# A change to a kernel

A Trainium2 kernel in raw Bass. Each change is traced through the code before it is run; then its result is given, and at the end why.

## The inputs

From the reference program:

~~~python
kernel_name = 'mk_lm_tower_d1_tok_ids1024_r4_e93758'
~~~

The reference program's inputs, by name, type and shape:

~~~text
x: int32 [16, 1024]
L0_tok_weight: float32 [256, 50257]
L0_tok_bias: float32 [256]
L0_attn_w_qkv: float32 [768, 256]
L0_attn_b_qkv: float32 [768]
L0_attn_w_out: float32 [256, 256]
L0_attn_b_out: float32 [256]
L0_ffn_gate_w: float32 [16, 256]
L0_ffn_w1: float32 [16, 256, 512]
L0_ffn_w2: float32 [16, 512, 256]
~~~

## The kernel

This version passes the check below. Parts that the changes do not touch are left out, as marked.

~~~python
from contextlib import ExitStack
import concourse.bass as bass
from concourse import mybir
P = 128
F32 = mybir.dt.float32
F32R = mybir.dt.float32r
BF16 = mybir.dt.bfloat16
I32 = mybir.dt.int32
U32 = mybir.dt.uint32
ALU = mybir.AluOpType
ACT = mybir.ActivationFunctionType
AX = mybir.AxisListType
EPS = 1e-5
HEADS = 16
HD = 16
G = 4
HG = HEADS // G
C = 256
CC = C // P
N = 1024
NT = N // P
E_ = 16
F = 512
FC = F // P
STEPS = 2 * NT * 2
WIN = G * STEPS
LEAD = 42
PAIR = 2
HALF = P // PAIR
# ... lines 30 to 32 left out
K_TERMS = (0, 1, 0)
ROW = C + 2
TE = 5
# ... lines 36 to 38 left out
QK_AT = (0, 32, 64, 100)
# ... lines 40 to 49 left out
STAT1_AT = (22, 23, 32, 33, 34, 35, 36, 37, 38)
# ... lines 51 to 76 left out
SMALL = table_of_small_work()
def small_work(t):
    return SMALL.get(t)
def wait(eng, sem, value):
    if value > 0:
        eng.wait_ge(sem, value)
def attention_and_routing(nc, dram, NB, CAP):
    SLOTS = E_ * CAP
    SB = CAP // TE // P
    ctx = ExitStack()
    with ctx:
        def sb(name, shape, dt=F32):
            return ctx.enter_context(nc.sbuf_tensor(name, shape, dt))
        def sem(name):
            return ctx.enter_context(nc.semaphore(name))
        ident = sb("ident", [P, P])
        before_bf = sb("before_bf", [P, P], BF16)
        ones_bf = sb("ones_bf", [P, P], BF16)
# ... lines 95 to 98 left out
        wqk = sb("wqk", [P, CC, G, P])
        wv = sb("wv", [P, CC, C])
        wo = sb("wo", [P, CC, C])
        gw = sb("gw", [P, CC, 32])
        b_qk = sb("b_qk", [P, G])
# ... lines 104 to 106 left out
        b_tok = sb("b_tok", [P, C])
        tok = sb("tok", [P, NT], I32)
        emb = sb("emb", [P, NT, C])
        stat1 = sb("stat1", [P, NT, 6])
        mv1 = sb("mv1", [P, NT, 2])
        rstd1 = sb("rstd1", [P, NT])
        xn = sb("xn", [P, NT, C])
        xnT = sb("xnT", [P, CC, N])
        qk_full = sb("qk_full", [P, N])
        qk_part = [sb(f"qk_part{i}", [P, N], F32R) for i in range(2)]
        q_stack = [sb(f"q_stack{g}", [P, PAIR * N], F32R) for g in range(G)]
        k_stack = [sb(f"k_stack{g}", [P, PAIR * N], F32R) for g in range(G)]
# ... lines 119 to 121 left out
        max_part = sb("max_part", [P, 2 * PAIR, 2, PAIR * NT], F32R)
        max_rows = sb("max_rows", [2 * HG * NT, P])
        probs = [sb(f"probs{i}", [P, HG, 512]) for i in range(2)]
        oT = sb("oT", [P, 2, 512])
        rsum = sb("rsum", [P, 2, 4 * HG])
        o_n = sb("o_n", [P, NT, C])
        turned = sb("turned", [P, CC, N])
        base = sb("base", [P, NT, C])
        h2 = sb("h2", [P, NT, C])
# ... lines 131 to 133 left out
        xn2 = sb("xn2", [P, NT, ROW])
        gate_t = sb("gate_t", [P, 2 * P])
        gate_e = sb("gate_e", [P, NT, E_])
        gate_p = sb("gate_p", [P, NT, E_])
# ... lines 138 to 142 left out
        hot = [sb(f"hot{k}", [P, NT, E_]) for k in range(2)]
        hot_bf = sb("hot_bf", [P, NT, E_], BF16)
        carry_bf = sb("carry_bf", [P, E_], BF16)
        hot_sum = sb("hot_sum", [P, E_])
        picked = [sb(f"picked{k}", [P, NT, E_]) for k in range(2)]
        rank = sb("rank", [P, NT, 2])
# ... lines 149 to 151 left out
        var1_sb = sb("var1_sb", [P, NT])
        var2_sb = sb("var2_sb", [P, NT])
        s2_ps = ctx.enter_context(nc.psum_tensor("s2_ps", [P, 3, 512], F32))
        s1_ps = ctx.enter_context(nc.psum_tensor("s1_ps", [P, 3, 512], F32))
        o_ps = ctx.enter_context(nc.psum_tensor("o_ps", [P, 512], F32))
        m_ps = ctx.enter_context(nc.psum_tensor("m_ps", [P, 512], F32))
        consts = sem("consts")
# ... lines 159 to 165 stand in the diff
        rstd1_s = sem("rstd1_s")
        xn_s = sem("xn_s")
        x_turn = sem("x_turn")
        xT_s = sem("xT_s")
        qk_s = sem("qk_s")
        qk_fulls = sem("qk_fulls")
        qk_out = sem("qk_out")
        split_s = sem("split_s")
        stack_in = [sem(f"stack_in{g}") for g in range(G)]
# ... lines 175 to 180 left out
        max_turn = sem("max_turn")
        max_rows_s = sem("max_rows_s")
# ... lines 183 to 186 left out
        oT_s = sem("oT_s")
        o_turn = sem("o_turn")
        rsum_s = sem("rsum_s")
        on_s = sem("on_s")
        on_turn = sem("on_turn")
# ... lines 192 to 198 left out
        h2_s = sem("h2_s")
# ... lines 200 to 204 left out
        x2_turn = sem("x2_turn")
        x2T_s = sem("x2T_s")
        gate_mm = sem("gate_mm")
        gate_t_s = sem("gate_t_s")
# ... lines 209 to 221 left out
        BLOCKS = E_ * TE
        CONSTS = 11 + G
        def taken(work, w):
            name, lu, part = work
            u, b = w * G + lu, w + lu // G
            return {
                "o_turn": (on_s, u * 2 + part + 1), "qk": (qk_out, u * 2 + part // 2 + 1), "v": (v_s, u * 2 + part + 1),
                "max_turn": (max_rows_s, u + 1), "on_turn": (onT_s, b * 4 + part + 1), "out": (h2_s, b * NT + part + 1),
                "x_turn": (xT_s, b * 4 + part + 1), "x2_turn": (x2T_s, b * 4 + part + 1), "gate": (gate_s if part else gate_t_s, b + 1),
                "rank": (picked_s, b * 2 + 2),
            }[name]
        def windows(window):
            for w in range(-1, NB + 1):
# ... lines 235 to 240 stand in the diff
                for dst, src in ((wqk, dram["wqk"]), (wv, dram["wv"]), (wo, dram["wo"]), (gw, dram["gw"]), (b_qk, dram["b_qk"]), (b_v, dram["b_v"])):
                    sp.dma_start(dst.ap(), src).then_inc(loads, 16)
                for dst, src in ((b_tok, dram["b_tok"]), (b_o, dram["b_o"])):
                    sp.dma_start(dst[:, :], src.rearrange("(a n) -> a n", a=1).broadcast_to((P, C))).then_inc(loads, 16)
                def window(w, flags):
                    prv, cur, nxt = flags
# ... lines 247 to 253 stand in the diff
                            if at == 0:
                                sp.wait_ge(consts, CONSTS)
                                sp.dma_start(dram["spare"], empty[:, :, 0:C]).then_inc(zeroed, 16)
                            if at % 5 in (1, 3) and at // 5 * 2 + at % 5 // 2 < BLOCKS:
# ... lines 258 to 265 stand in the diff
                                for r in range(PAIR):
# ... lines 267 to 274 stand in the diff
                                sp.dma_start(q_stack[(g + 1) % G][HALF * r + KQ:HALF * r + KS, :].bitcast(F32),
                                             max_rows[32 * r:32 * r + 32, :]).then_inc(max_in[(g + 1) % G], 16)
                        if t == OUT_AT[-1] + 2 and prv:
                            wait(sp, h2_s, w * NT)
                            sp.dma_start(dram["out"][w - 1], h2[:, :, :]).then_inc(h2_st, 16)
                windows(window)
                wait(sp, h2_st, 16 * NB)
            @block.gpsimd
            def _(pool):
                pool.memset(ident[:, :], 0.0).then_inc(consts, 1)
                pool.memset(ones_bf[:, :], 1.0).then_inc(consts, 1)
                pool.memset(minus_half[:, :], -0.5).then_inc(consts, 1)
                pool.memset(empty[:, :, :], 0.0).then_inc(consts, 1)
                pool.memset(carry_bf[:, :], 0.0).then_inc(consts, 1)
                pool.iota(expert_iota[:, :], pattern=[[1, E_]], base=0, channel_multiplier=0,
# ... lines 290 to 292 left out
                pool.memset(max_part[:, :, :, :].bitcast(F32), 0.0).then_inc(consts, 1)
                pool.wait_ge(consts, 8)
                pool.iota(empty[:, :, C], pattern=[[P, SB]], base=NB * N, channel_multiplier=1,
# ... lines 296 to 300 left out
                for g in range(G):
                    pool.memset(v_sb[:, g, :, :, HD:32], 0.0).then_inc(v_init, 1)
# ... lines 303 to 307 left out
                def spread(mv, var, rstd, stat_done, var_done, rstd_done, b):
                    wait(pool, stat_done, b * (2 * NT) + 2 * NT)
                    pool.tensor_scalar(var, mv[:, :, 1], EPS, None, ALU.add).then_inc(var_done, 1)
# ... lines 311 to 313 left out
                def normalise(src, mv, rstd, dst, out_done, n):
                    pool.tensor_scalar(dst[:, n, 0:C], src[:, n, :], mv[:, n, 0:1], rstd[:, n:n + 1],
                                       ALU.subtract, ALU.mult).then_inc(out_done, 1)
                def parts_of_maxima(u):
                    pool.wait_ge(row_max_s, u + 1)
                    wait(pool, max_turn, u)
                    by_row = row_max[:, :].rearrange("p (r j) -> p r j", r=PAIR)
                    pool.tensor_copy(max_part[:, 0:PAIR, 0, :], by_row).then_inc(parts_s, 1)
                    pool.wait_ge(parts_s, u * 2 + 1)
                    pool.tensor_tensor(max_part[:, 0:PAIR, 1, :], by_row, max_part[:, 0:PAIR, 0, :].bitcast(F32), ALU.subtract).then_inc(parts_s, 1)
                def window(w, flags):
                    prv, cur, nxt = flags
                    for t in range(WIN):
                        g, o = t // STEPS, t % STEPS
                        if t - QK_AT[g] in (4, 8) and here(flags, g + 2):
                            half, u = (t - QK_AT[g]) // 4 - 1, w * G + g + 2
                            cols = slice(512 * half, 512 * half + 512)
                            wait(pool, qk_fulls, u * 2 + half + 1)
                            wait(pool, qk_out, u * 2 + half + 1)
                            pool.tensor_tensor(qk_part[1][:, cols], qk_full[:, cols], qk_part[0][:, cols].bitcast(F32), ALU.subtract).then_inc(split_s, 1)
                        if t in GATHER_AT and nxt:
                            n = GATHER_AT.index(t)
                            if n == 0:
# ... lines 337 to 347 stand in the diff
                            wait(pool, base_s, w + 1)
                            pool.tensor_copy(h2[:, :, :], base[:, :, :]).then_inc(held_s, 1)
                        if t == BASE_AT and nxt:
# ... lines 351 to 357 stand in the diff
                            wait(pool, x_turn, (w + 1) * 4)
                            spread(mv1, var1_sb[:, :], rstd1, stats1, var1, rstd1_s, w + 1)
                        if t in LN1_ROWS_AT and nxt and cur:
                            normalise(emb, mv1, rstd1, xn, xn_s, LN1_ROWS_AT.index(t))
                        if t == LN2_AT and prv:
                            wait(pool, x2_turn, (w - 1) * 4)
                            wait(pool, sent, (w - 1) * 16 * 2 * NT)
                            spread(mv2, var2_sb[:, :], rstd2, stats2, var2, rstd2_s, w - 1)
                        if t in LN2_ROWS_AT and prv and cur:
                            normalise(h2, mv2, rstd2, xn2, xn2_s, LN2_ROWS_AT.index(t))
                        if (t + LEAD) % STEPS == 1 and here(flags, (t + LEAD) // STEPS - 1):
                            parts_of_maxima(w * G + (t + LEAD) // STEPS - 1)
                        for k in range(2):
                            n = t - SEND_AT[k]
                            if not prv or not 0 <= n < NT:
# ... lines 373 to 376 left out
                            elif n == 0:
                                wait(pool, sent, (w * 2 - 1) * (16 * NT))
                                pool.tensor_copy(xn2[:, :, C + 1], weight2[:, :, 1]).then_inc(second_s, 1)
                                wait(pool, second_s, w)
                            for n in range(n, n + 1 if t < WIN - 1 else NT):
                                pool.indirect_dma_start(dram["slots"], bass.IndirectOffsetOnAxis(ap=slot_at[:, n, k:k + 1], axis=0),
                                                        xn2[:, n, :], None, bounds_check=SLOTS - 1, oob_is_err=False).then_inc(sent, 16)
# ... lines 384 to 386 left out
                wait(pool, sent, NB * 16 * 2 * NT)
            @block.scalar
            def _(act):
                def empty_small(t, w, flags):
                    work = small_work(t - 1)
                    if work is None or not here(flags, work[1]):
                        return
# ... lines 394 to 399 stand in the diff
                        half = part // 2
# ... lines 401 to 419 stand in the diff
                            "on_turn": (on_turn, onT_s, turned, gate_mm, b),
                            "x2_turn": (x2_turn, x2T_s, turned, out_mm, b * NT + NT),
                        }[name]
# ... lines 423 to 439 stand in the diff
                    for t in range(WIN):
                        g, o = t // STEPS, t % STEPS
                        for at, lu, nh in ((O_AT[0], g, 0), (O_AT[1], g - 1, 1)):
                            if o == at and here(flags, lu):
                                u = w * G + lu
                                act.wait_ge(av_s, u * NT * 2 + nh * NT + NT)
# ... lines 446 to 451 stand in the diff
                                wait(act, av_s, w * (WIN // 2) + t // 2 - 1)
                            for i in range(2):
                                act.wait_ge(s2_s, (w * WIN + t) * 2 + i + 1)
                                act.activation(probs[(t // 2) % 2][:, 2 * hp + i, :], s2_ps[:, ((w * WIN + t) * 2 + i) % RING, :], ACT.Exp,
                                               scale=HD ** -0.5).then_inc(exp_s, 1)
                act.wait_ge(loads, 16 * LOADS)
                windows(window)
            @block.vector
            def _(dve):
                def then(ins, s, value):
                    ins.then_inc(s, 1)
                    dve.wait_ge(s, value)
                def statistics(src, stat, mv, stat_done, b, n):
                    if n < NT:
                        dve.bn_stats(stat[:, n, :], src[:, n, :]).then_inc(stat_done, 1)
                    if n > 0:
                        wait(dve, stat_done, b * (2 * NT) + max(2 * n - 2, 1))
                        dve.bn_aggr(mv[:, n - 1, :], stat[:, n - 1, :]).then_inc(stat_done, 1)
                def normalise(src, mv, rstd, dst, rstd_done, out_done, b):
# ... lines 471 to 474 left out
                def choose_experts(b, at):
# ... lines 476 to 481 left out
                    elif at in (1, 2):
                        wait(dve, route, k + 2)
                        for n in range(4 * at - 4, 4 * at):
                            dve.max(top8[:, n, :], gate_p[:, n, :]).then_inc(route, 1)
                    elif at in (3, 4):
                        wait(dve, route, k + 2 + NT)
                        for n in range(4 * at - 12, 4 * at - 8):
                            dve.max_index(top8_at[:, n, :], top8[:, n, :], gate_p[:, n, :]).then_inc(route, 1)
                    elif at == 5:
                        dve.wait_ge(route, k2)
                        then(dve.tensor_tensor(gsum[:, :], top8[:, :, 0], top8[:, :, 1], ALU.add), route, k2 + 1)
                        then(dve.tensor_scalar(gsum[:, :], gsum[:, :], 1e-6, None, ALU.add), route, k2 + 2)
                        then(dve.reciprocal(gsum[:, :], gsum[:, :]), route, k2 + 3)
                        dve.tensor_tensor(weight2[:, :, :], top8[:, :, 0:2], gsum[:, :].unsqueeze(2).broadcast_to((P, NT, 2)),
                                          ALU.mult).then_inc(route, 1)
                        dve.tensor_copy(sel[:, :, :], top8_at[:, :, 0:2]).then_inc(route, 1)
                    elif at in (6, 7):
                        dve.wait_ge(route, k2 + 5)
                        dve.tensor_tensor(hot[at - 6][:, :, :], expert_iota[:, :].unsqueeze(1).broadcast_to((P, NT, E_)),
                                          sel[:, :, at - 6:at - 5].broadcast_to((P, NT, E_)), ALU.is_equal).then_inc(route, 1)
                    elif at == 8:
# ... lines 503 to 513 stand in the diff
                        dve.wait_ge(picked_s, b * 2 + 2)
                        for i in range(2):
                            dve.tensor_reduce(rank[:, :, i], picked[i][:, :, :], AX.X, ALU.add).then_inc(route2, 1)
                        dve.tensor_reduce(hot_sum[:, :], hot_bf[:, :, :].rearrange("p n e -> p e n"), AX.X, ALU.add).then_inc(route2, 1)
                    elif at == 2:
                        dve.wait_ge(route2, k + 3)
                        dve.tensor_tensor(carry_bf[:, :], carry_bf[:, :], hot_sum[:, :], ALU.add).then_inc(route2, 1)
                        dve.tensor_scalar(valid[:, :, :], rank[:, :, :], float(CAP), None, ALU.is_lt).then_inc(route2, 1)
                        dve.scalar_tensor_tensor(slot[:, :, :], sel[:, :, :], float(CAP), rank[:, :, :], ALU.mult, ALU.add).then_inc(route2, 1)
                    elif at == 3:
                        dve.wait_ge(route2, k + 6)
                        then(dve.scalar_tensor_tensor(slot[:, :, :], slot[:, :, :], float(SLOTS), valid[:, :, :], ALU.subtract, ALU.mult), route2, k + 7)
                        wait(dve, sent, b * 16 * 2 * NT)
                        dve.tensor_scalar(slot_at[:, :, :], slot[:, :, :], float(SLOTS), None, ALU.add).then_inc(slots_s, 1)
                        dve.tensor_copy(xn2[:, :, C], token[:, :]).then_inc(slots_s, 1)
                        dve.tensor_copy(xn2[:, :, C + 1], weight2[:, :, 0]).then_inc(slots_s, 1)
                    elif at == 4:
                        dve.wait_ge(slots_s, b * 3 + 3)
                        dve.tensor_scalar(token[:, :], token[:, :], float(N), None, ALU.add).then_inc(route2, 1)
                        dve.wait_ge(route2, k + 8)
                def empty_small(t, w, flags):
                    work = small_work(t - 1)
                    if work is None or not here(flags, work[1]):
# ... lines 537 to 545 stand in the diff
                            wait(dve, on_turn, b * 4)
                        dst = o_n[:, 4 * part:4 * part + 4, 64 * gb:64 * gb + 64].rearrange("p n (h d) -> p n h d", h=HG)
                        dve.tensor_tensor(dst, heads[:, :, :, 0:HD], sums.unsqueeze(3).broadcast_to((P, 4, HG, HD)), ALU.mult).then_inc(on_s, 1)
# ... lines 549 to 557 stand in the diff
                        g, o = t // STEPS, t % STEPS
                        ahead = t + LEAD
                        lu, step = ahead // STEPS, ahead % STEPS
                        empty_small(t, w, flags)
                        if here(flags, lu):
                            u = w * G + lu
                            for i in range(2):
                                dve.wait_ge(s1_s, u * 64 + step * 2 + i + 1)
                                at = S1_ROWS[i] * (PAIR * NT) + step // 2
                                dve.tensor_reduce(half_max[u % 2][:, at, step % 2:step % 2 + 1], s1_ps[:, (u * SC + step * 2 + i) % RING, :], AX.X, ALU.max).then_inc(s1_max, 1)
                        if step == 0 and here(flags, lu - 1):
                            u = w * G + lu - 1
                            dve.wait_ge(s1_max, (u + 1) * SC)
                            wait(dve, parts_s, u * 2)
                            dve.tensor_reduce(row_max[:, :], half_max[u % 2][:, :, :], AX.X, ALU.max).then_inc(row_max_s, 1)
                        if prv and (t - 3 in OUT_AT or t == OUT_AT[-1] + 4):
                            n = OUT_AT.index(t - 3) if t - 3 in OUT_AT else NT
                            wait(dve, h2_s, (w - 1) * NT + min(n + 1, NT))
                            if n == 0:
# ... lines 577 to 592 stand in the diff
                            normalise(h2, mv2, rstd2, xn2, rstd2_s, xn2_s, w - 1)
                        if GATE_AT[1] + 1 < t <= GATE_AT[1] + 10 and prv:
# ... lines 595 to 603 stand in the diff
                dve.wait_ge(b_mm, 1)
                dve.tensor_tensor(b_o[:, :], m_ps[:, 0:C], b_o[:, :], ALU.add).then_inc(b_o_s, 1)
# ... lines 606 to 630 stand in the diff
                    elif name == "v":
# ... lines 632 to 657 stand in the diff
                        if part == 0:
# ... lines 659 to 684 stand in the diff
                        g, o = t // STEPS, t % STEPS
                        nh, mt, hp = o // 16, (o % 16) // 2, o % 2
                        if here(flags, lu) and step == 0:
                            pe.wait_ge(stack_in[lu % G], (w + lu // G + 1) * 192)
                        if cur and o == 0:
                            pe.wait_ge(max_in[g], (w + 1) * 16 * PAIR)
                        def scores_for_max(i):
                            u, gb, r = w * G + lu, lu % G, S1_ROWS[i]
                            at, pair, n = HALF * r, step // (2 * NT), step // 2 % NT
                            cols = pair * N + step % 2 * 512
                            block = u * SC + 2 * step + i
                            wait(pe, s1_max, block - RING + 1)
                            pe.matmul(s1_ps[:, block % RING, :], q_stack[gb][at:at + KQ, pair * N + n * P:pair * N + n * P + P],
                                      k_stack[gb][at:at + KQ, cols:cols + 512], start=True, stop=True).then_inc(s1_s, 1)
                        def scores_less_max(r):
                            at, cols = HALF * r, hp * N + nh * 512
                            block = (w * WIN + t) * 2 + r
                            wait(pe, exp_s, block - RING + 1)
                            pe.matmul(s2_ps[:, block % RING, :], k_stack[g][at:at + KS, hp * N + mt * P:hp * N + mt * P + P],
                                      q_stack[g][at:at + KS, cols:cols + 512], start=True, stop=True).then_inc(s2_s, 1)
                        if cur:
# ... lines 706 to 709 left out
                        if cur:
                            scores_less_max(1)
                        work = small_work(t // 2 * 2)
                        lp = t // 2 - 1
                        halves = cur and not (work is not None and here(flags, work[1])) and 0 < lp % NT < NT - 1
                        if (t % 2 == 1 or halves) and (cur if lp >= 0 else prv):
                            q = w * (WIN // 2) + lp
                            g, mt = (lp // 16) % G, lp % NT
                            cols = slice(256 * (t % 2), 256 * (t % 2) + 256) if halves else slice(0, 512)
# ... lines 719 to 721 left out
                            if mt == 0:
                                wait(pe, oT_s, w * (2 * G) + lp // NT)
                            for hh in range(HG):
                                last = pe.matmul(o_ps[32 * hh:32 * hh + 32, cols], v_sb[:, g, mt, hh, :], probs[lp % 2][:, hh, cols],
                                                 start=(mt == 0), stop=(mt == NT - 1))
                            if t % 2 == 1:
                                last.then_inc(av_s, 1)
# ... lines 729 to 740 stand in the diff
                    last = pe.matmul(m_ps[:, 0:C], b_v_wide[:, c, :], wo[:, c, :], start=(c == 0), stop=(c == CC - 1))
                last.then_inc(b_mm, 1)
                pe.wait_ge(b_o_s, 1)
                windows(window)
def experts(nc, dram, CAP):
    ST = CAP // TE
    SB = ST // P
    YB = (SB + 1) // 2
    PAIRS = E_ // 2
    NI = E_ * TE
# ... lines 751 to 754 left out
    with ctx:
        def sb(name, shape, dt=F32):
            return ctx.enter_context(nc.sbuf_tensor(name, shape, dt))
        def sem(name):
            return ctx.enter_context(nc.semaphore(name))
        ident = sb("x_ident", [P, P])
        w1_raw = sb("w1_raw", [P, CC, F])
# ... lines 762 to 764 left out
        rows = [sb(f"rows{i}", [P, SB, ROW]) for i in range(2)]
# ... lines 766 to 771 left out
        turn_ps = ctx.enter_context(nc.psum_tensor("turn_ps", [P, CC, 512], F32))
        hid_ps = ctx.enter_context(nc.psum_tensor("hid_ps", [P, FC, 512], F32))
        y_ps = ctx.enter_context(nc.psum_tensor("y_ps", [P, 2, 512], F32))
# ... lines 775 to 793 left out
        with nc.Block() as block:
# ... lines 795 to 896 left out
            def _(pe):
                def turn(i, par, nth):
                    pe.wait_ge(rows_in[par], nth * 16)
                    wait(pe, rowsT_lo, i)
                    for c in range(CC):
                        for n in range(SB):
                            last = pe.transpose(turn_ps[:, c, n * P:(n + 1) * P], rows[par][:, n, c * P:(c + 1) * P], ident[:, :])
                    last.then_inc(turn_mm, 1)
                def first_product(i, par, e_par):
                    pe.wait_ge(rowsT_lo, i + 1)
                    for f in range(FC):
                        wait(pe, gelu_s, (i - 1) * (2 * FC) + 2 * f + 2)
                        terms = [(c, a, b) for c in range(CC) for a, b in PARTS]
                        for c, a, b in terms:
                            last = pe.matmul(hid_ps[:, f, 0:ST], w1[e_par][a][:, c, f * P:(f + 1) * P], rowsT[par][b][:, c, :],
                                             start=((c, a, b) == terms[0]), stop=((c, a, b) == terms[-1]))
                        last.then_inc(hid_mm, 1)
                def second_product(i, par, e_par, w_parts):
                    pe.wait_ge(hid_lo, i * FC + FC)
                    pe.wait_ge(w_lo, w_parts)
                    for q in range(YB):
                        wait(pe, y_s, (i - 1) * YB + q + 1)
                        for n in range(2 * q, min(2 * q + 2, SB)):
                            terms = [(f, a, b) for f in range(FC) for a, b in PARTS]
                            for f, a, b in terms:
                                last = pe.matmul(y_ps[:, q, (n % 2) * C:(n % 2) * C + C], hid[par][a][:, f, n * P:(n + 1) * P],
                                                 w2[e_par][b][:, f, :], start=((f, a, b) == terms[0]), stop=((f, a, b) == terms[-1]))
                        last.then_inc(y_mm, 1)
                def body(j, first, last):
                    for k in range(2 * TE):
# ... lines 927 to 930 left out
                        if not (last and k == 2 * TE - 1):
                            nth = j * TE + (k + 1) // 2 + 1
# ... lines 933 to 939 left out
def lm_tower(nc, a, NB):
    CAP = int(1.25 * NB * N * 2 / E_)
    SLOTS = E_ * CAP
    ST = CAP // TE
# ... lines 944 to 990 left out
~~~

## The check

Each version is built for the chip and then run in the instruction-level simulator with its race detector on. The run must end, and the outputs must be finite and agree with the reference within bounds. A version can fail by a data race, a semaphore race, a deadlock, NaN or inf, wrong values, a read of memory that it has not written, or a refusal by the build. The simulator fills memory that was never written with NaN and refuses most reads of bytes that still belong to an earlier tile. The race detector takes semaphore waits and drains, with what follows from them, as order. Queue order serves between TensorE's matmuls and transposes, except in the row-tile case below; on another engine it does not order a compute instruction's write after an earlier compute instruction's read, whatever the distance. It also counts as data races, when nothing orders them, two engines on one PSUM bank and 32-partition quadrant, reads included; two matmuls from different row tiles of one tiling mode into one bank and quadrant; and two Pool instructions in which different Q7 cores both read or both write the same 16 partitions, the cores being counted from each operand's start partition. A wait on an engine's compute instruction covers its earlier compute instructions. Most reads of SBUF or PSUM bytes last written under another tensor's name are refused, padding included.

## Change 1, to the kernel above

~~~diff
--- before.py
+++ after.py
@@ -159,7 +159,7 @@
         ones_s = sem("ones_s")
         loads = sem("loads")
         tok_in = sem("tok_in")
-        emb_in = sem("emb_in")
+        emb_in = [sem(f"emb_in{n}") for n in range(NT)]
         emb_b = sem("emb_b")
         stats1 = sem("stats1")
         var1 = sem("var1")
@@ -235,6 +235,18 @@
                 window(w, (w >= 1, 0 <= w < NB, w + 1 < NB))
         def here(flags, lu):
             return flags[lu // G + 1]
+        def numbers(w):
+            flags, k, nth = (w >= 1, 0 <= w < NB, w + 1 < NB), -1, {}
+            for t in sorted(SMALL):
+                name, lu, part = SMALL[t]
+                if here(flags, lu):
+                    k += not (name == "qk" and part % 2 == 1)
+                    nth[t] = k
+            return nth
+        ENDS = {w: numbers(w) for w in (-1, NB)}
+        def bank(w, t):
+            k = ENDS[w][t] % 4 if w in ENDS else 0
+            return m_ps[:, :] if k == 0 else s2_ps[:, k - 1, :]
         with nc.Block() as block:
             @block.sync
             def _(sp):
@@ -247,7 +259,8 @@
                     for t in range(WIN):
                         g, o = t // STEPS, t % STEPS
                         if t == 0 and nxt:
-                            wait(sp, emb_in, (w + 1) * 16 * NT)
+                            for n in range(NT):
+                                wait(sp, emb_in[n], (w + 1) * 16)
                             sp.dma_start(tok[:, :], dram["tok"][w + 1]).then_inc(tok_in, 16)
                         if 0 <= w < 2:
                             at = w * WIN + t
@@ -258,8 +271,8 @@
                                 sp.dma_start(dram["slots_t"][at // 5 * 2 + at % 5 // 2], empty[:, :, :]).then_inc(zeroed, 16)
                         if t == QK_AT[g] + 8 and here(flags, g + 2):
                             u, gb, b = w * G + g + 2, (g + 2) % G, w + (g + 2) // G
-                            if w < 0:
-                                sp.wait_ge(ones_s, PAIR * G)
+                            if u < G:
+                                sp.wait_ge(ones_s, PAIR * (u + 1))
                             wait(sp, split_s, u * 2 + 2)
                             wait(sp, s2_s, (u - G + 1) * SC)
                             for n in range(3):
@@ -267,8 +280,9 @@
                                     rows, frm = slice(HALF * r + n * HD, HALF * r + (n + 1) * HD), 32 * r
                                     sp.dma_start(q_stack[gb][rows, :].bitcast(F32),
                                                  qk_part[Q_TERMS[n]][frm:frm + 32, :].bitcast(F32)).then_inc(stack_in[gb], 16)
-                                    sp.dma_start(k_stack[gb][rows, :].bitcast(F32),
-                                                 qk_part[K_TERMS[n]][HALF + frm:HALF + frm + 32, :].bitcast(F32)).then_inc(stack_in[gb], 16)
+                                    if w >= 0:
+                                        sp.dma_start(k_stack[gb][rows, :].bitcast(F32),
+                                                     qk_part[K_TERMS[n]][HALF + frm:HALF + frm + 32, :].bitcast(F32)).then_inc(stack_in[gb], 16)
                         if o == MAX_AT + 1 and here(flags, g + 1):
                             wait(sp, max_rows_s, w * G + g + 2)
                             for r in range(PAIR):
@@ -337,11 +351,12 @@
                                 wait(pool, tok_in, (w + 1) * 16 + 16)
                                 wait(pool, base_s, w + 1)
                             pool.indirect_dma_start(emb[:, n, :], None, dram["table"],
-                                                    bass.IndirectOffsetOnAxis(ap=tok[:, n:n + 1], axis=0)).then_inc(emb_in, 16)
+                                                    bass.IndirectOffsetOnAxis(ap=tok[:, n:n + 1], axis=0)).then_inc(emb_in[n], 16)
                         if t == EMB_AT and nxt and cur:
-                            wait(pool, emb_in, (w + 2) * 16 * NT)
+                            for n in range(NT):
+                                wait(pool, emb_in[n], (w + 2) * 16)
                             pool.tensor_tensor(emb[:, :, :], emb[:, :, :], b_tok[:, :].unsqueeze(1).broadcast_to((P, NT, C)),
-                                               ALU.add).then_inc(emb_b, 1)
+                                               ALU.add).then_inc(emb_b, NT)
                         if t == HOLD_AT and cur:
                             wait(pool, h2_st, w * 16)
                             wait(pool, xn2_s, w * NT)
@@ -351,7 +366,7 @@
                             if w < 0:
                                 pool.wait_ge(b_o_s, 1)
                             wait(pool, held_s, w + 1)
-                            wait(pool, emb_b, w + 2)
+                            wait(pool, emb_b, (w + 2) * NT)
                             pool.tensor_tensor(base[:, :, :], emb[:, :, :], b_o[:, :].unsqueeze(1).broadcast_to((P, NT, C)),
                                                ALU.add).then_inc(base_s, 1)
                         if t == LN1_AT and nxt:
@@ -394,6 +409,7 @@
                     name, lu, part = work
                     u, b, gb = w * G + lu, w + lu // G, lu % G
                     b_before, g_before = w + (lu - 1) // G, (lu - 1) % G
+                    ps = bank(w, t - 1)
                     if name == "qk":
                         if part % 2 == 0:
                             return
@@ -401,19 +417,19 @@
                         cols = slice(512 * half, 512 * half + 512)
                         act.wait_ge(qk_s, u * 2 + half + 1)
                         wait(act, split_s, (u - 1) * 2 + half + 1)
-                        act.activation(qk_full[:, cols], m_ps[:, :], ACT.Identity, bias=b_qk[:, gb:gb + 1]).then_inc(qk_fulls, 1)
+                        act.activation(qk_full[:, cols], ps[:, :], ACT.Identity, bias=b_qk[:, gb:gb + 1]).then_inc(qk_fulls, 1)
                         wait(act, stack_in[g_before], (b_before + 1) * 192)
-                        act.activation(qk_part[0][:, cols], m_ps[:, :], ACT.Identity, bias=b_qk[:, gb:gb + 1]).then_inc(qk_out, 1)
+                        act.activation(qk_part[0][:, cols], ps[:, :], ACT.Identity, bias=b_qk[:, gb:gb + 1]).then_inc(qk_out, 1)
                     elif name == "v":
                         act.wait_ge(v_turn, u * 2 + part + 1)
                         wait(act, av_s, (u + 2 - G) * 2 * NT)
                         act.activation(v_sb[:, gb:gb + 2, 2 * part:2 * part + 2, :, 0:HD].rearrange("p g n h d -> p g (n h) d"),
-                                       m_ps[:, 0:C].rearrange("p (n h g d) -> p g (n h) d", n=2, g=2, h=HG),
+                                       ps[:, 0:C].rearrange("p (n h g d) -> p g (n h) d", n=2, g=2, h=HG),
                                        ACT.Copy).then_inc(v_s, 1)
                     elif name == "max_turn":
                         act.wait_ge(max_turn, u + 1)
                         wait(act, max_in[g_before], (b_before + 1) * 16 * PAIR)
-                        act.activation(max_rows[:, :], m_ps[0:2 * HG * NT, 0:P], ACT.Copy).then_inc(max_rows_s, 1)
+                        act.activation(max_rows[:, :], ps[0:2 * HG * NT, 0:P], ACT.Copy).then_inc(max_rows_s, 1)
                     elif name in ("x_turn", "on_turn", "x2_turn"):
                         came, went, dst, free, n = {
                             "x_turn": (x_turn, xT_s, xnT, v_turn, b * NT),
@@ -423,17 +439,17 @@
                         act.wait_ge(came, b * 4 + part + 1)
                         wait(act, free, n)
                         act.activation(dst[:, :, 2 * P * part:2 * P * part + 2 * P],
-                                       m_ps[:, :].rearrange("p (c n) -> p c n", c=CC), ACT.Copy).then_inc(went, 1)
+                                       ps[:, :].rearrange("p (c n) -> p c n", c=CC), ACT.Copy).then_inc(went, 1)
                     elif name == "gate":
                         if part == 0:
                             act.wait_ge(gate_mm, b + 1)
                             wait(act, gate_turn, b)
-                            act.activation(gate_t[:, :], m_ps[:, 0:2 * P], ACT.Copy).then_inc(gate_t_s, 1)
+                            act.activation(gate_t[:, :], ps[:, 0:2 * P], ACT.Copy).then_inc(gate_t_s, 1)
                         else:
                             act.wait_ge(gate_turn, b + 1)
                             wait(act, route, b * ROUTE1)
                             act.activation(gate_e[:, :, :].rearrange("p (i n) e -> p i n e", n=2),
-                                           m_ps[:, 0:2 * P].rearrange("p (n i e) -> p i n e", n=2, i=4)[:, :, :, 0:E_], ACT.Exp,
+                                           ps[:, 0:2 * P].rearrange("p (n i e) -> p i n e", n=2, i=4)[:, :, :, 0:E_], ACT.Exp,
                                            scale=-1.0).then_inc(gate_s, 1)
                 def window(w, flags):
                     prv, cur, nxt = flags
@@ -446,6 +462,15 @@
                                 wait(act, o_turn, (u - 1) * 2 + nh + 1)
                                 act.activation(oT[:, nh, :], o_ps[:, :], ACT.Copy).then_inc(oT_s, 1)
                         empty_small(t, w, flags)
+                        if w < 0 and t == QK_AT[g] + 8 and here(flags, g + 2):
+                            u = w * G + g + 2
+                            act.wait_ge(ones_s, PAIR * (u + 1))
+                            act.wait_ge(split_s, u * 2 + 2)
+                            for n in range(3):
+                                for r in range(PAIR):
+                                    rows, frm = slice(HALF * r + n * HD, HALF * r + (n + 1) * HD), HALF + 32 * r
+                                    act.dma_start(k_stack[u][rows, :].bitcast(F32),
+                                                  qk_part[K_TERMS[n]][frm:frm + 32, :].bitcast(F32)).then_inc(stack_in[u], 16)
                         if cur:
                             hp = t % 2
                             if hp == 0:
@@ -503,11 +528,11 @@
                         dve.wait_ge(route, k2 + 7)
                         wait(dve, rank_mm, b)
                         dve.tensor_tensor(hot_bf[:, :, :], hot[0][:, :, :], hot[1][:, :, :], ALU.add).then_inc(route, 1)
-                def give_slots(b, at):
+                def give_slots(b, at, ps=None):
                     k = b * ROUTE2
                     if at == 0:
                         dve.wait_ge(rank_mm, b + 1)
-                        ranks = m_ps[:, 0:NT * E_].rearrange("p (n e) -> p n e", n=NT)
+                        ranks = ps[:, 0:NT * E_].rearrange("p (n e) -> p n e", n=NT)
                         for i in range(2):
                             dve.tensor_tensor(picked[i][:, :, :], ranks, hot[i][:, :, :], ALU.mult).then_inc(picked_s, 1)
                     elif at == 1:
@@ -537,9 +562,10 @@
                         return
                     name, lu, part = work
                     u, b, gb = w * G + lu, w + lu // G, lu % G
+                    ps = bank(w, t - 1)
                     if name == "o_turn":
                         dve.wait_ge(o_turn, u * 2 + part + 1)
-                        heads = m_ps[:, :].rearrange("p (n h d) -> p n h d", n=4, h=HG)
+                        heads = ps[:, :].rearrange("p (n h d) -> p n h d", n=4, h=HG)
                         sums = rsum[:, part, :].rearrange("p (n h) -> p n h", n=4)
                         then(dve.reciprocal(sums, heads[:, :, :, HD]), rsum_s, u * 2 + part + 1)
                         if gb == 0:
@@ -549,9 +575,9 @@
                     elif name == "out":
                         dve.wait_ge(out_mm, b * NT + part + 1)
                         dve.wait_ge(held_s, b + 1)
-                        dve.tensor_tensor(h2[:, part, :], m_ps[:, 0:C], h2[:, part, :], ALU.add).then_inc(h2_s, 1)
+                        dve.tensor_tensor(h2[:, part, :], ps[:, 0:C], h2[:, part, :], ALU.add).then_inc(h2_s, 1)
                     elif name == "rank":
-                        give_slots(b, 0)
+                        give_slots(b, 0, ps)
                 def window(w, flags):
                     prv, cur, nxt = flags
                     for t in range(WIN):
@@ -577,16 +603,20 @@
                                 wait(dve, xn2_s, (w - 1) * NT)
                             statistics(h2, stat2, mv2, stats2, w - 1, n)
                         if t == EMB_AT and nxt and not cur:
-                            dve.wait_ge(emb_in, (w + 2) * 16 * NT)
-                            dve.tensor_tensor(emb[:, :, :], emb[:, :, :], b_tok[:, :].unsqueeze(1).broadcast_to((P, NT, C)),
-                                              ALU.add).then_inc(emb_b, 1)
-                        if t in STAT1_AT and nxt:
-                            dve.wait_ge(emb_b, w + 2)
+                            for n in range(NT):
+                                dve.wait_ge(emb_in[n], 16)
+                                then(dve.tensor_tensor(emb[:, n, :], emb[:, n, :], b_tok[:, :], ALU.add), emb_b, n + 1)
+                                statistics(emb, stat1, mv1, stats1, 0, n)
+                            statistics(emb, stat1, mv1, stats1, 0, NT)
+                        if t in STAT1_AT and nxt and cur:
+                            dve.wait_ge(emb_b, (w + 2) * NT)
                             if t == STAT1_AT[0]:
                                 wait(dve, xn_s, (w + 1) * NT)
                             statistics(emb, stat1, mv1, stats1, w + 1, STAT1_AT.index(t))
                         if not cur and nxt and t == LN1_AT:
                             normalise(emb, mv1, rstd1, xn, rstd1_s, xn_s, w + 1)
+                            for n in range(1, G):
+                                ones(n)
                         if not cur and prv and t == LN2_AT:
                             dve.wait_ge(x2_turn, (w - 1) * 4)
                             dve.wait_ge(sent, (w - 1) * (16 * 2 * NT))
@@ -595,9 +625,10 @@
                             choose_experts(w - 1, t - GATE_AT[1] - 2)
                         if RANK_AT + 1 < t <= RANK_AT + 5 and prv:
                             give_slots(w - 1, t - RANK_AT - 1)
-                for g in range(G):
+                def ones(g):
                     for r in range(PAIR):
                         dve.memset(k_stack[g][HALF * r + 32:HALF * r + HALF, :].bitcast(F32), -1.0).then_inc(ones_s, 1)
+                ones(0)
                 dve.wait_ge(consts, CONSTS)
                 dve.wait_ge(loads, 16 * LOADS)
                 dve.tensor_copy(b_v_wide[:, :, :], b_v[:, :].unsqueeze(2).broadcast_to((P, CC, P))).then_inc(b_wide_s, 1)
@@ -606,25 +637,25 @@
                 windows(window)
             @block.tensor
             def _(pe):
-                def turn4(src, part, done):
+                def turn4(ps, src, part, done):
                     for c in range(CC):
                         for n in range(2):
-                            last = pe.transpose(m_ps[:, (2 * c + n) * P:(2 * c + n + 1) * P],
+                            last = pe.transpose(ps[:, (2 * c + n) * P:(2 * c + n + 1) * P],
                                                 src[:, 2 * part + n, c * P:(c + 1) * P], ident[:, :])
                     last.then_inc(done, 1)
-                def do_small(work, w):
+                def do_small(work, w, ps):
                     name, lu, part = work
                     u, b, gb = w * G + lu, w + lu // G, lu % G
                     if name == "o_turn":
                         pe.wait_ge(oT_s, u * 2 + part + 1)
                         for n in range(4):
-                            last = pe.transpose(m_ps[:, n * P:(n + 1) * P], oT[:, part, n * P:(n + 1) * P], ident[:, :])
+                            last = pe.transpose(ps[:, n * P:(n + 1) * P], oT[:, part, n * P:(n + 1) * P], ident[:, :])
                         last.then_inc(o_turn, 1)
                     elif name == "qk":
                         half, c = part // 2, part % 2
                         if c == 0:
                             pe.wait_ge(xT_s, b * 4 + 2 * half + 2)
-                        last = pe.matmul(m_ps[:, :], wqk[:, c, gb, :], xnT[:, c, 512 * half:512 * half + 512],
+                        last = pe.matmul(ps[:, :], wqk[:, c, gb, :], xnT[:, c, 512 * half:512 * half + 512],
                                          start=(c == 0), stop=(c == CC - 1))
                         if c == CC - 1:
                             last.then_inc(qk_s, 1)
@@ -632,26 +663,26 @@
                         for n in range(2):
                             at = P * (2 * part + n)
                             for c in range(CC):
-                                last = pe.matmul(m_ps[:, P * n:P * n + P], xnT[:, c, at:at + P], wv[:, c, 64 * gb:64 * gb + P],
+                                last = pe.matmul(ps[:, P * n:P * n + P], xnT[:, c, at:at + P], wv[:, c, 64 * gb:64 * gb + P],
                                                  start=(c == 0), stop=(c == CC - 1))
                         last.then_inc(v_turn, 1)
                     elif name == "max_turn":
                         pe.wait_ge(parts_s, u * 2 + 2)
-                        pe.transpose(m_ps[:, 0:P], max_part[:, :, :, :].rearrange("p r a n -> p (r a n)").bitcast(F32),
+                        pe.transpose(ps[:, 0:P], max_part[:, :, :, :].rearrange("p r a n -> p (r a n)").bitcast(F32),
                                      ident[:, :]).then_inc(max_turn, 1)
                     elif name == "on_turn":
                         pe.wait_ge(on_s, b * G * 2 + G * 2)
-                        turn4(o_n, part, on_turn)
+                        turn4(ps, o_n, part, on_turn)
                     elif name == "x_turn":
                         pe.wait_ge(xn_s, b * NT + 2 * part + 2)
-                        turn4(xn, part, x_turn)
+                        turn4(ps, xn, part, x_turn)
                     elif name == "x2_turn":
                         pe.wait_ge(xn2_s, b * NT + 2 * part + 2)
-                        turn4(xn2, part, x2_turn)
+                        turn4(ps, xn2, part, x2_turn)
                     elif name == "out":
                         pe.wait_ge(onT_s, b * 4 + part // 2 + 1)
                         for c in range(CC):
-                            last = pe.matmul(m_ps[:, 0:C], turned[:, c, part * P:part * P + P], wo[:, c, :],
+                            last = pe.matmul(ps[:, 0:C], turned[:, c, part * P:part * P + P], wo[:, c, :],
                                              start=(c == 0), stop=(c == CC - 1))
                         last.then_inc(out_mm, 1)
                     elif name == "gate":
@@ -659,26 +690,30 @@
                             pe.wait_ge(x2T_s, b * 4 + 4)
                             for c in range(CC):
                                 for i in range(4):
-                                    last = pe.matmul(m_ps[32 * i:32 * i + 32, 0:2 * P], gw[:, c, :], turned[:, c, 2 * P * i:2 * P * i + 2 * P],
+                                    last = pe.matmul(ps[32 * i:32 * i + 32, 0:2 * P], gw[:, c, :], turned[:, c, 2 * P * i:2 * P * i + 2 * P],
                                                      start=(c == 0), stop=(c == CC - 1))
                             last.then_inc(gate_mm, 1)
                         else:
                             pe.wait_ge(gate_t_s, b + 1)
                             for n in range(2):
-                                last = pe.transpose(m_ps[:, n * P:(n + 1) * P], gate_t[:, n * P:(n + 1) * P], ident[:, :])
+                                last = pe.transpose(ps[:, n * P:(n + 1) * P], gate_t[:, n * P:(n + 1) * P], ident[:, :])
                             last.then_inc(gate_turn, 1)
                     elif name == "rank":
                         pe.wait_ge(route, b * ROUTE1 + ROUTE1)
                         wait(pe, route2, b * ROUTE2)
                         flat = hot_bf[:, :, :].rearrange("p n e -> p (n e)")
-                        pe.matmul(m_ps[:, 0:NT * E_], before_bf[:, :], flat, start=True, stop=False)
+                        pe.matmul(ps[:, 0:NT * E_], before_bf[:, :], flat, start=True, stop=False)
                         for n in range(1, NT):
-                            pe.matmul(m_ps[:, n * E_:NT * E_], ones_bf[:, :], flat[:, 0:(NT - n) * E_], start=False, stop=False)
-                        pe.matmul(m_ps[:, 0:NT * E_], ones_bf[:, :], carry_bf[:, :].unsqueeze(1).broadcast_to((P, NT, E_)),
+                            pe.matmul(ps[:, n * E_:NT * E_], ones_bf[:, :], flat[:, 0:(NT - n) * E_], start=False, stop=False)
+                        pe.matmul(ps[:, 0:NT * E_], ones_bf[:, :], carry_bf[:, :].unsqueeze(1).broadcast_to((P, NT, E_)),
                                   start=False, stop=True).then_inc(rank_mm, 1)
                 def window(w, flags):
                     prv, cur, nxt = flags
                     before = ("max_turn", 0, 0) if cur else ("o_turn", -1, 0) if prv else None
+                    users = {}
+                    if w == 0:
+                        for work in last_four:
+                            wait(pe, *taken(work, -1))
                     for t in range(WIN):
                         ahead = t + LEAD
                         lu, step = ahead // STEPS, ahead % STEPS
@@ -729,12 +764,22 @@
                         work = small_work(t)
                         if work is not None and here(flags, work[1]):
                             held = work[0] == "qk" and work[2] % 2 == 1
-                            if before is not None and not held:
+                            if w in ENDS:
+                                k = ENDS[w][t]
+                                if k >= 4 and not held:
+                                    wait(pe, *taken(users[k - 4], w))
+                                elif k == 0 and before is not None:
+                                    wait(pe, *taken(before, w))
+                                users[k] = work
+                                last_four[k % 4] = work
+                            elif not held:
                                 wait(pe, *taken(before, w))
-                            do_small(work, w)
-                            before = work
+                                before = work
+                            else:
+                                before = work
+                            do_small(work, w, bank(w, t))
+                last_four = [None] * 4
                 pe.wait_ge(consts, CONSTS)
-                pe.wait_ge(ones_s, PAIR * G)
                 pe.wait_ge(loads, 16 * LOADS)
                 pe.wait_ge(b_wide_s, 1)
                 for c in range(CC):
~~~

### Trace

1. The hunks in order.
- `emb_in` becomes NT=8 semaphores.
- `numbers`, `ENDS` and `bank` are new: in windows -1 and NB the small work rotates over m_ps and s2_ps banks 0 to 2.
- SP waits per `emb_in[n]`, waits `ones_s` by u, and loads k_stack only for w >= 0.
- Pool: per-tile semaphores; `emb_b` goes up by NT.
- ACT: small work reads `ps`. In w < 0 ACT issues the k_stack DMAs.
- DVE: `ps`; in window -1 each tile is added and measured at EMB_AT; `ones(1..3)` move to LN1_AT.
- PE: `ps`; waits on the work four numbers back; `last_four` is waited at w=0; the start wait on `ones_s` is gone.

2. Gathers. Each window adds 16 to each `emb_in[n]`. At w=0, SP waits 16 per tile before reloading tok, and Pool at EMB_AT waits 32. One DMA per semaphore is in flight per window, so no partial fill is mistaken for completion. DVE in window -1 waits 16, the full count of its tile. Closed.

3. `emb_b`. DVE adds 1 eight times, giving 8; Pool at w=0 adds 8, giving 16. BASE_AT waits (w+2)*NT: 8, then 16. DVE statistics in cur windows wait 16 at w=0. Is an engine increment of 8 allowed? The Trainium skill overview gives "compute semaphores by 1" as the form used, with no printed refusal of another value. This stays a small build risk, not a demonstrated fault.

4. Statistics in window -1. n=0: one increment. n=1: bn_stats makes 2, wait 1, aggr makes 3. n=2: bn_stats makes 4, wait 2, and increment 2 was stat[1]. n=7: bn_stats is increment 14. n=8: wait 14, aggr makes 16. Pool's `spread` waits 2*NT=16. Each tile's add is followed by a wait for n+1 before bn_stats reads it. b_tok is covered by `wait_ge(loads, ...)` on DVE. Pool's gathers need tok_in and base_s >= 0 (no wait), so DVE waiting here does not form a cycle. STAT1 is guarded with cur, so nothing is counted twice.

5. ACT's k DMAs. At w=-1, `here(flags, g + 2)` holds for g=2,3, so u = 0,1, at t=72 and t=108. Rows 64r+16n take 16 x 2048 elements from 32 x 1024: equal counts, and the source is HALF+32r as before. Per u, SP adds 6*16 for q and ACT adds 6*16 for k: 192, what PE waits for. Can a mixed partial count pass? All readers wait for the full 192, and the next round on stack_in[0], u=4, is issued after `wait(sp, s2_s, SC)`, which follows PE's own wait in queue order. ACT's wait for u=1 is met before that too. Closed.

6. Could ACT hang on `split_s >= u*2+2`? It needs Pool at QK_AT+8, which needs ACT's own qk_out u*2+2. SMALL is left out, but small work stands at even t and Pool splits at +4 and +8, which fits parts at +0, +2, +4, +6; ACT then empties part 3 at +7, before the DMA. Even a part at +7 would be emptied at +8 by `empty_small`, which comes first. The sources are rewritten only after `wait(act, stack_in[g_before], 192)`: at u=1, lu=5, g_before=0, b_before=0. qk_part[1] follows through qk_out. No cycle.

7. Ones. DVE fills rows 64r+32 to 64r+63. DMA term n=2 overwrites rows 64r+32 to 64r+47, so it must follow. ACT waits PAIR*(u+1): 2, 4; SP waits 2, 4, 6, 8 for u = 0..3. DVE issues them g by g, so the counts name the right stacks. PE reads k_stack only after stack_in, whose DMAs were issued after those waits. For u=2 at w=0 the SP wait is 6. The removed PE wait is thus replaced transitively. `ones` is defined before `windows(window)` runs, so the closure resolves.

8. Bank numbering. A held qk part keeps its partner's k; the passing version already kept both parts adjacent in m_ps without a wait, so nothing stands between them. The emptier uses `bank(w, t - 1)`, the same key PE used. At t=0 small_work(-1) must be None, as in the code before; for qk part 0, ACT returns before any read. Accumulation pairs stay in one bank and start with start=True. The `ps` views are 2-D [128, 512] slices, sliced further in free columns and in quadrants 32i; no bank is crossed.

9. Reuse. k=4 waits `taken(users[0])`, the reader's own semaphore; k=5 waits users[1], and so on. For k=0 in window -1, m_ps was read for b_o and PE waited b_o_s. For k=0 in window NB, `before` is o_turn of lu=-1, as in the old first wait. Then k=1, 2, 3 in window NB have no wait: may ACT still read s2_ps with exp? Work is at even t, so k=1 is at t >= 2 at the earliest. At t=1, lp=-1 with prv, PE does the final AV product over all four probs heads, which needs all exps of window NB-1. Its wait lies in lines 719 to 721, left out, but those unchanged lines must order PE after ACT's probs writes for that product. That covers the last s2 reads.

10. Entering window 0. `last_four` holds the last user of each bank, and PE waits all four before scores_less_max at t=0. Older users were waited by k+4. Their empties run in window -1 on ACT, at t at most 127, and do not need window 0. With four x_turns and qk parts present no slot remains None. The last_four list exists before `windows` is called.

11. Lost side effects of the old serial waits. Which PE work has no operand wait? "v": it reads xnT columns 256*part with no xT_s wait. If v directly follows x_turn 0..3, its number is four more, and `taken(users[k - 4])` is xT_s for exactly that part. If qk goes first, half 1 waits xT_s b*4+4. Either order is covered; only an unprinted interleaving could differ, and QK_AT[2]=64 needs all xT soon. v_sb read by AV in window 0: every v work is waited by k+4 or by `last_four`.

12. The others in window NB: o_turn waits oT_s, on_turn waits on_s, out waits onT_s, x2_turn waits xn2_s, gate waits x2T_s then gate_t_s, rank waits route. The overwrite of `turned` waits gate_mm or out_mm in ACT. oT overwrite waits o_turn. gate_t waits gate_turn. None leaned on m_ps alone.

13. PSUM collisions. Two engines meet in one bank only through a named count. Row-tiled scores and full transposes into an s2 bank are separated by exp_s one way, and the other way by last_four. Within s2_ps no other tensor name is involved.

14. Weighing. Riskiest is PE writing s2_ps at k=1 to 3 of window NB; the AV step at t=1 closes it. Next is v reading xnT, closed by the four-back wait or qk's wait. Residual doubt is the hidden SMALL order and the increment of 8. The forecast is a pass.

Verdict before the run: it passes the check (chance of passing: 82 in 100).

### Result

The version passed the check. It also gave the right result on a Trainium2 chip.

## Why change 1 passed

A near version failed with a data race:

~~~text
PsumBankConflict: PSUM bank conflict (core 0): PE WRITE(m_ps) and the earlier DVE READ(m_ps) both use PSUM bank 7, partitions 0-31, and nothing orders them: the earlier instruction is DVE instruction #5641 and engine PE is only synchronized with DVE instructions through #5628.
Prior Instruction I-26837 : DVE TensorTensor wait:S[rsum_s]>=127 out=[dt.float32@o_n_set+192:[[2048, 128], [256, 4], [1, 64]]] in=[dt.float32@m_ps_set:[[512, 128], [32, 16], [1, 16]], dt.float32@rsum_set:[[32, 128], [1, 16], [0, 16]]] op=AluOpType.mult  update:S[on_s]++1
[cut]
~~~

From that version to this one:

~~~diff
--- before.py
+++ after.py
@@ -710,5 +710,5 @@
                 def window(w, flags):
                     prv, cur, nxt = flags
-                    before = ("max_turn", 0, 0) if cur else ("rank", -2 * G, 0) if prv else None
+                    before = ("max_turn", 0, 0) if cur else ("o_turn", -1, 0) if prv else None
                     users = {}
                     if w == 0:
~~~

The rotation could most easily break at its first trip in window NB. Bank number 0 is `m_ps`, and its previous reader ran in window NB-1, so `users` holds nothing for it. The only guard is `elif k == 0 and before is not None`, which waits on `taken(before, w)`.

Here `before` is `("o_turn", -1, 0)`. That gives u = NB*G - 1 and waits `on_s` for u*2+1. The near version named `("rank", -2 * G, 0)`, which is a wait on `picked_s` for (NB-2)*2+2, the rank work of block NB-2. It says nothing of the later `o_turn` reader.

The message names that reader: the DVE multiply with `S[rsum_s]>=127` that updates `on_s`. 127 = u*2+part+1 gives u = 63, part 0. With NB = 16, inferred from this, it is exactly the work that the passing line waits for: `on_s` >= 127. PE was synchronized only through #5628, the read is #5641.

The deciding rule is that two engines on one PSUM bank and quadrant need an order. It comes from the message and the check, and the Trainium skill's PSUM page gives it for the chip too. The bad version on a chip was not run.

The trace in hindsight. The forecast was right. Step 9 decided it: "before is o_turn of lu=-1" is the line whose lack the near version shows. The step did not compute the wait or show that part 0 is the last reader. Step 14 ranked k=1 to 3 as riskiest, while the shown failure sits at k=0. Steps 6, 9, 10 and 11 rest on the left-out table `SMALL`, and step 9 also on the left-out AV waits. The pass settles for the check the doubt of step 3 about adding NT = 8, and the chip run gave the right result with it.

To carry over. When small work rotates over PSUM banks, check for the first use of each bank in a window that the seeded wait, or another wait that PE has passed before, covers the bank's last reader from the window before, by computing the semaphore and its value.
